# A change to a kernel

A Trainium2 kernel in raw Bass. Each change is traced through the code before it is run; then its result is given, and at the end why.

## The inputs

The reference program's inputs, by name, type and shape:

~~~text
L0_attn_x: float32 [2, 2048, 256]
L0_attn_norm_w: float32 [256]
L0_attn_in_proj_w: float32 [1024, 256]
L0_attn_conv_w: float32 [512, 4]
L0_attn_conv_b: float32 [512]
L0_attn_x_proj_w: float32 [48, 512]
L0_attn_dt_proj_w: float32 [512, 16]
L0_attn_dt_proj_b: float32 [512]
L0_attn_A_log: float32 [512, 16]
L0_attn_D: float32 [512]
L0_attn_out_proj_w: float32 [256, 512]
L0_ffn_w1_w: float32 [1024, 256]
L0_ffn_w1_s: float32 [1024]
L0_ffn_w2_w: float32 [1024, 256]
L0_ffn_w2_s: float32 [1024]
L0_ffn_h1_w: float32 [1024, 1024]
L0_ffn_h1_s: float32 [1024]
L0_ffn_h2_w: float32 [1024, 1024]
L0_ffn_h2_s: float32 [1024]
L0_ffn_w3_w: float32 [256, 1024]
L0_ffn_w3_s: float32 [256]
~~~

## The kernel

This version passes the check below. Parts that the changes do not touch are left out, as marked.

~~~python
from contextlib import ExitStack
import concourse.bass as bass
from concourse import mybir
ALU = mybir.AluOpType
ACT = mybir.ActivationFunctionType
AX = mybir.AxisListType
F32 = mybir.dt.float32
F32R = mybir.dt.float32r
I32 = mybir.dt.int32
P = 128
T = 256
TT = T // P
# ... lines 13 to 15 left out
class Steps:
    def __init__(self, sem, names):
        self.sem, self.names = sem, list(names)
        self.per_chunk = len(self.names)
    def at(self, chunk, name):
        return chunk * self.per_chunk + (2 * self.per_chunk + self.names.index(name) + 1)
    def piece(self, chunk, index):
        return chunk * (16 * self.per_chunk) + index * 16 + (2 * self.per_chunk + 1) * 16
def build(nc, x, in_proj, x_proj, dt_proj, out_proj, w1, w2, h1, h2, w3, cols, w3_s, out):
    B, L, DM = x.shape
    R, DI = dt_proj.shape
    N = (x_proj.shape[1] - R) // 2
    HID = w1.shape[1]
    CONV = 4
    DT, KM, HM = DI // P, DM // P, HID // P
    CHUNKS = B * L // T
    PER_SEQ = L // T
    assert B == 2 and PER_SEQ % 2 == 0 and N % 2 == 0 and (DT, KM, HM, TT) == (4, 2, 8, 2) and DM == T
    at, col_at = 0, {}
# ... lines 35 to 40 left out
    x_out = out.rearrange("b (c t p) d -> (b c) p t d", t=TT, p=P)
    ctx = ExitStack()
    with ctx:
        def sb(name, shape, dt=F32):
            return ctx.enter_context(nc.sbuf_tensor(name, shape, dt))
        def pb(name, shape):
            return ctx.enter_context(nc.psum_tensor(name, shape, F32))
        def sem(name):
            return ctx.enter_context(nc.semaphore(name))
        w_in = sb("w_in", [P, KM, 2 * DI])
        AT_DT, AT_C = 2 * 32, 3 * 32
        XC = AT_C + N
        w_x = sb("w_x", [P, DT, XC])
        w_dt = sb("w_dt", [AT_DT + R, DI])[AT_DT:AT_DT + R, :]
        w_out = sb("w_out", [P, DT, DM])
        w_1 = sb("w_1", [P, KM, HID], F32R)
        w_2 = sb("w_2", [P, KM, HID], F32R)
        w_h1 = sb("w_h1", [P, HM, HID], F32R)
        w_h2 = sb("w_h2", [P, HM, HID], F32R)
        w_3 = sb("w_3", [P, HM, DM], F32R)
        s_3 = sb("s_3", [P, DM])
        col = sb("col", [P, COLS])
        A = sb("A", [P, DT * N])
        ident = sb("ident", [P, P])
# ... lines 65 to 74 stand in the diff
        hn = e_sp[:, 0:2, :]
        hT = e_sp[:, 2:4, :]
        dtx = xdbl[AT_DT:AT_DT + R, :]
        all_stats = sb("stats", [P, 3, TT, 6])
        hstat, tstat, fstat = (all_stats[:, i, :, :] for i in range(3))
        moments = sb("moments", [P, 3, TT, 2])
        hmv, tmv, fmv = (moments[:, i, :, :] for i in range(3))
        hsm = sb("hsm", [P, 12, TT])
        LOADS, PER_LOAD = 8, N // 8
        Bs = sb("Bs", [P, 2, PER_LOAD, T])
        b_rows = nc.dram_tensor("b_rows", [2, N * T], F32, kind="Internal")
        acc = sb("acc", [P, TT, DI])
        S = [sb(f"S{i}", [P, DT, T]) for i in range(3)]
# ... lines 88 to 95 left out
        xt = sb("xt", [P, TT, DM])
        o = sb("o", [P, TT, DM])
        x1_both = sb("x1", [P, 2, TT, DM])
        x1 = [x1_both[:, i, :, :] for i in range(2)]
        xf_hi = sb("xf_hi", [P, KM, T], F32R)
        Rw = sb("Rw", [P, HM, T])
        Ghi = sb("Ghi", [P, HM, T], F32R)
        Glo = sb("Glo", [P, HM, T], F32R)
        xf_lo = sb("xf_lo", [P, KM, T], F32R)
        xfT_hi, xfT_lo = xf_hi[:, :, :], xf_lo[:, :, :]
        mr = [sb(f"mr{i}", [P, 2, TT]) for i in range(2)]
        tsm = sb("tsm", [P, 12, TT])
        fsm = sb("fsm", [P, 6, TT])
        SC = HID
        w_piece = sb("w_piece", [P, 2 * P])
# ... lines 111 to 114 left out
        LAYER_PIECES = HM * HM // 2
        TAIL_PIECES = 2 * HM + LAYER_PIECES
        END_PIECES = LAYER_PIECES + TT * HM
        dA = [pb(f"dA{i}", [P, 2, T]) for i in range(2)]
        sT = [pb(f"sT{i}", [P, DI]) for i in range(TT)]
        hP = [pb(f"hP{i}", [P, 2, T]) for i in range(2)]
        fP = [pb(f"fP{i}", [P, 2, T]) for i in range(2)]
        def c_(name, i, n=1):
            return col[:, col_at[name] + i:col_at[name] + i + n]
        B_ORDER = [(i + HM // 4) % (HM // 2) for i in range(HM // 2)]
        head_vec = Steps(sem("head_vec"),
                         ["x_stats", "x_aggr", "tap0", "tap1", "tap2",
                          "t1", "res", "log1p", "delta"])
        scan_vec = Steps(sem("scan_vec"),
                         [f"{k}{n}" for n in range(N) for k in ("d01_", "d23_")])
        acc_vec = Steps(sem("acc_vec"), [f"y{t}_{n}" for n in range(N) for t in range(TT)])
        tail_vec = Steps(sem("tail_vec"),
                         ["y_d0", "y_d1", "yz0", "yz1", "o_add", "o_stats", "o_aggr", "x_stats", "x_aggr", "xf_lo"] + [f"b{m}" for i in B_ORDER for m in (2 * i, 2 * i + 1)])
        end_vec = Steps(sem("end_vec"),
                        ["stats", "aggr"])
        head_act = Steps(sem("head_act"),
                         ["hn", "hT", "halo", "z0", "z1", "u0", "u1", "cbase", "silu0", "silu1",
                          "zs", "dtx", "ct", "v0", "v1", "e", "l", "first_decay"])
        decay_act = Steps(sem("decay_act"), [f"{k}{n}" for n in range(N) for k in ("e01_", "e23_")])
        carry_act = Steps(sem("carry_act"), [f"h{n}" for n in range(N)])
        tail_act = Steps(sem("tail_act"),
                         ["o_base", "o_norm", "xf", "xf_hi"] + [f"a{m}" for m in range(HM)]
                         + ["silu1", "silu0", "hi0_1", "hi0_0"] + [f"h1_{m}" for m in range(HM - 1)]
                         + ["gelu1_0", f"h1_{HM - 1}", "hi1_0", "gelu1_1", "hi1_1"])
        end_act = Steps(sem("end_act"), [f"h2_{m}" for m in range(HM - 1)]
                        + ["gelu2_0", f"h2_{HM - 1}", "hi2_0", "gelu2_1", "hi2_1", "w3", "norm"])
        head_pe = Steps(sem("head_pe"), ["hT", "z0", "z1", "u0", "u1", "xp", "cT", "d0", "d1"])
        turn_pe = Steps(sem("turn_pe"), [f"t{t}_{n}" for n in range(N) for t in range(TT)])
        tail_pe = Steps(sem("tail_pe"),
                        ["yT0", "yT1", "out", "xfT"] + [f"a{i}" for i in range(HM // 2)] + [f"b{i}" for i in B_ORDER]
                        + [f"h1_{m}" for m in range(HM)])
        end_pe = Steps(sem("end_pe"), [f"h2_{m}" for m in range(HM)] + ["w3"])
        head_pool = Steps(sem("head_pool"), ["first_rate", "X"])
        ROOT = ["minus", "w", "h", "g", "s", "sw", "n", "r", "nmr"]
        head_ln = Steps(sem("head_ln"), ["minus", "w1", "v", "w", "h", "g", "s", "sw", "n", "r", "nmr", "mr"])
        tail_ln = Steps(sem("tail_ln"), [f"{s}_{k}" for s in "ox" for k in ROOT])
        end_ln = Steps(sem("end_ln"), ROOT)
        carry_pool = Steps(sem("carry_pool"), ["low", "high"])
        scan_pool = Steps(sem("scan_pool"), [f"{k}{n}" for n in range(N) for k in ("product", "dBu")])
        tail_pool = Steps(sem("tail_pool"), ["x1", "lo0_1", "lo0_0"])
        end_pool = Steps(sem("end_pool"), ["lo1_0", "lo1_1", "lo2_0", "lo2_1", "out", "sum"])
        xh_in = Steps(sem("xh_in"), ["dma"] * 15 + ["landed"])
        xt_in = Steps(sem("xt_in"), ["dma"] * 15 + ["landed"])
        b_stored = Steps(sem("b_stored"), ["dma"] * 15 + ["landed"])
        b_in = [Steps(sem(f"b_in{i}"), range(LOADS // 2)) for i in range(2)]
        out_stored = Steps(sem("out_stored"), ["dma"] * 15 + ["landed"])
        tail_piece_in = Steps(sem("tail_piece_in"), range(TAIL_PIECES))
# ... lines 167 to 172 stand in the diff
        stage_in = [sem(f"stage_in{i}") for i in range(3)]
        stage_hi = sem("stage_hi")
# ... lines 175 to 186 left out
        def start(eng, *steps):
            for s in steps:
                eng.sem_inc(s.sem, 2 * s.per_chunk)
        def iterate(engine, body):
            body(-1, 1, head=True, prepare=True)
            body(0, 0, scan=True, head=True)
            body(1, 1, scan=True, head=True, tail=True)
            with engine.Fori(0, CHUNKS // 2 - 2) as j:
                body(j * 2 + 2, 0, scan=True, head=True, tail=True, end=True,
                     seq_start=(j * 2 == PER_SEQ - 2), j=j)
                body(j * 2 + 3, 1, scan=True, head=True, tail=True, end=True,
# ... lines 198 to 205 stand in the diff
                return []
            return [s for s in range(len(STAGES))
# ... lines 208 to 219 left out
        def ring(par, use):
            return fP[(par + USES.index(use)) % 2]
        def last_reader(c, use, tail=True, end=True):
            def reader(c, name):
# ... lines 224 to 235 left out
                return (tail_act if name[0] == "a" else tail_vec), c - 1, f"{name[0]}{2 * int(name[1:]) + 1}"
            assert len(USES) % 2 == 1
            at = USES.index(use) - 2
            while at >= 0:
                of_end = USES[at] == "w3" or USES[at].startswith("h2")
                if end if of_end else tail:
# ... lines 242 to 247 stand in the diff
            start(sp, xh_in, xt_in, out_stored, tail_piece_in, end_piece_in)
            sp.sem_inc(tail_piece_in.sem, 30 * TAIL_PIECES)
            sp.sem_inc(end_piece_in.sem, 30 * END_PIECES)
# ... lines 251 to 272 left out
            def tiles_of(layer):
                return layer.rearrange("(q k p) (m n) -> m q p k n", k=2, p=P, n=P)
            pairs = HM // 2
            piece = w_piece[:, :].rearrange("p (k n) -> p k n", k=2)
            def body(c, par, scan=False, head=False, tail=False, end=False, prepare=False,
# ... lines 278 to 314 left out
                if end:
                    sp.wait_ge(end_pool.sem, end_pool.at(c - 2, "sum"))
                    sp.dma_start(x_out[c - 2], x1[par][:, :, :]).then_inc(out_stored.sem, 16)
                if head and not (isinstance(c, int) and c + 2 >= CHUNKS):
                    sp.wait_ge(head_act.sem, head_act.at(c + 1, "hn"))
                    sp.dma_start(xh[:, :, :], x_in[c + 2]).then_inc(xh_in.sem, 16)
                if scan:
                    sp.wait_ge(tail_pool.sem, tail_pool.at(c - 1, "x1"))
                    sp.dma_start(xt[:, :, :], x_in[c]).then_inc(xt_in.sem, 16)
                if prepare:
# ... lines 325 to 334 stand in the diff
                pool.memset(consts[:, i, :], v).then_inc(carry_clear, 1)
            pool.wait_ge(carry_clear, 2 + len(CONSTS))
            pool.memset(w_x[:, :, :], 0.0).then_inc(gaps_clear, 1)
            pool.memset(ones[:, :], 1.0).then_inc(ident_made, 1)
            pool.memset(ident[:, :], 0.0).then_inc(ident_made, 1)
# ... lines 340 to 358 left out
            def normal(steps, c, mark, mv, sm, row):
                w, g, s, m = (sm[:, i, :] for i in range(row + 2, row + 6))
                names = [mark + k for k in ROOT]
                pool.tensor_tensor(m, mv[:, :, 0], minus_one, ALU.mult).then_inc(steps.sem, 1)
                pool.tensor_tensor(w, mv[:, :, 1], ln_eps, ALU.add).then_inc(steps.sem, 1)
                root(steps, c, names[1:8], w, g, s, sm[:, row, :])
                pool.tensor_tensor(sm[:, row + 1, :], m, sm[:, row, :], ALU.mult).then_inc(steps.sem, 1)
# ... lines 366 to 370 left out
                    pool.wait_ge(head_pool.sem, head_pool.at(c, "X"))
# ... lines 372 to 404 left out
                pool.wait_ge(carry_pool.sem, carry_pool.at(c, ("low", "high")[half]))
            def head_step(h, hp, hs, first):
                if hs == 3:
                    pool.wait_ge(head_vec.sem, head_vec.at(h, "x_aggr"))
# ... lines 409 to 420 left out
                    pool.wait_ge(tail_act.sem, tail_act.at(h - 2, "o_base"))
# ... lines 422 to 425 left out
                    pool.wait_ge(head_vec.sem, head_vec.at(h, "delta"))
# ... lines 427 to 445 left out
                    pool.wait_ge(tail_act.sem, tail_act.at(f, "o_norm"))
                    pool.wait_ge(out_stored.sem, out_stored.at(f - 2, "landed"))
# ... lines 448 to 458 left out
                    pool.wait_ge(end_act.sem, end_act.at(g, "w3"))
# ... lines 460 to 468 left out
            def body(c, par, scan=False, head=False, tail=False, end=False, prepare=False,
                     seq_start=None, head_seq_start=None, j=None):
                for hs in range(HALVES):
                    n = hs // 2
                    if scan and hs == 9:
                        carry_in(c, 1, False if seq_start is None else seq_start)
                    if end and hs == 13:
                        end_step(c - 2, par, hs)
                    if tail and hs in (5, 7):
                        tail_step(c - 1, 1 - par, hs)
                    if scan and hs % 2 == 1 and n + 2 < N:
                        front(c, par, n + 2)
                    if end and hs != 13:
                        end_step(c - 2, par, hs)
                    if tail and hs not in (5, 7):
                        tail_step(c - 1, 1 - par, hs)
                    if head:
                        head_step(c + 1, 1 - par, hs, prepare if head_seq_start is None else head_seq_start)
# ... lines 487 to 495 stand in the diff
            def products(dst, lhs, rhs, k):
                for i in range(k):
                    mm = pe.matmul(dst, lhs(i), rhs(i), start=(i == 0), stop=(i == k - 1))
                return mm
            def split_products(dst, w, cols_, hi, lo, ks, used, landed, chunk, piece, second=None):
                last = len(ks) - 1
                if piece is not None and second is not None:
                    pe.wait_ge(*second)
# ... lines 504 to 521 left out
            def turn(c, par, n, t):
                if t == 0:
                    pe.wait_ge(scan_vec.sem, scan_vec.at(c, f"d23_{n}"))
                if n > 0:
                    pe.wait_ge(acc_vec.sem, acc_vec.at(c, f"y{t}_{n - 1}"))
                else:
                    pe.wait_ge(acc_vec.sem, acc_vec.at(c - 1, f"y{t}_{N - 1}"))
                for d in range(DT):
                    mm = pe.transpose(sT[t][:, d * P:(d + 1) * P], S[slot(par, n)][:, d, t * P:(t + 1) * P],
                                      ident[:, :])
                mm.then_inc(turn_pe.sem, 1)
# ... lines 533 to 535 left out
                    pe.wait_ge(head_vec.sem, head_vec.at(h - 1, "delta"))
# ... lines 537 to 577 left out
                    pe.wait_ge(tail_vec.sem, tail_vec.at(f, "xf_lo"))
# ... lines 579 to 586 left out
            def hidden1(f, fp, m, stream):
                second = None
                if m == 0:
                    pe.wait_ge(tail_pool.sem, tail_pool.at(f, "lo0_1"))
                    second = tail_pool.sem, tail_pool.at(f, "lo0_0")
                steps, chunk, name = last_reader(f + 1, f"h1_{m}")
                pe.wait_ge(steps.sem, steps.at(chunk, name))
                piece = 2 * HM + m * (HM // 2)
                split_products(ring(1 - fp, f"h1_{m}")[:, 0, :], w_h1, slice(m * P, (m + 1) * P), Ghi, Glo,
                               [(k + HM // 2) % HM for k in range(HM)],
                               tail_piece_used, tail_piece_in, f, piece if stream else None, second).then_inc(tail_pe.sem, 1)
# ... lines 598 to 629 left out
            def tail_step(f, fp, hs):
# ... lines 631 to 641 left out
                    pe.wait_ge(tail_vec.sem, tail_vec.at(f, "yz1"))
# ... lines 643 to 648 left out
                if hs == 12:
                    pe.wait_ge(tail_act.sem, tail_act.at(f, "xf"))
# ... lines 651 to 656 left out
                    mm.then_inc(tail_pe.sem, 1)
                parts = {15: (0, (0, 1)), 16: (0, (2, 3)), 17: (1, B_ORDER[:2]), 20: (1, B_ORDER[2:])}
                if hs in parts:
                    which, some = parts[hs]
                    with pe.If(some_lo[0] != 0):
                        for i in some:
                            branch(f, fp, which, i, True)
                    with pe.Else():
                        for i in some:
# ... lines 666 to 672 stand in the diff
                            hidden1(f, fp, m, True)
                    with pe.Else():
                        for m in some:
                            hidden1(f, fp, m, False)
            def end_step(g, gp, hs, tail):
# ... lines 678 to 687 left out
            def body(c, par, scan=False, head=False, tail=False, end=False, prepare=False,
                     seq_start=None, head_seq_start=None, j=None):
                for hs in range(HALVES):
# ... lines 691 to 705 left out
                    for s in stages_at(c, hs - 1):
                        pe.wait_ge(stage_marked, s + 1)
                        for i in range(2):
                            mm = pe.matmul(counts, ones[:, :], staging[s % 3][:, i * 2 * T:(i + 1) * 2 * T],
                                           start=(s == 0 and i == 0), stop=(s == len(STAGES) - 1 and i == 1))
                        mm.then_inc(stage_counted, 1)
                    if isinstance(c, int) and c == 1 and hs == 0:
# ... lines 713 to 721 stand in the diff
            act.preload_act_table_set(LN_EXP)
            act.activation(A[:, :], c_("A_log", 0, DT * N), ACT.Exp).then_inc(A_made, 1)
# ... lines 724 to 726 left out
            def round_stage(s):
# ... lines 728 to 730 left out
                act.copy(w[:, k:k + n, :], staging[s % 3].rearrange("p (k n) -> p k n", k=n)).then_inc(stage_hi, 1)
# ... lines 732 to 754 left out
                    act.wait_ge(b_stored.sem, b_stored.at(h, "landed"))
# ... lines 756 to 763 left out
            def normed(dst, src, sm, r):
                for t in range(TT):
                    a = act.activation(dst[:, t, :], src[:, t, :], ACT.Identity,
                                       scale=sm[:, r, t:t + 1], bias=sm[:, r + 1, t:t + 1])
                return a
# ... lines 769 to 818 left out
                    act.wait_ge(b_stored.sem, b_stored.at(h - 1, "landed"))
# ... lines 820 to 864 left out
            def tail_step(f, fp, hs):
                if hs == 2:
                    act.wait_ge(xt_in.sem, xt_in.at(f, "landed"))
                    act.wait_ge(end_pool.sem, end_pool.at(f - 2, "sum"))
                    normed(o, xt, mr[fp], 0).then_inc(tail_act.sem, 1)
                if hs == 6:
                    act.wait_ge(tail_ln.sem, tail_ln.at(f, "o_nmr"))
# ... lines 872 to 878 left out
                if hs in (16, 17):
                    if hs == 16:
                        act.wait_ge(end_pool.sem, end_pool.at(f - 1, "lo2_1"))
                    for i in (2 * hs - 32, 2 * hs - 31):
                        act.wait_ge(tail_pe.sem, tail_pe.at(f, f"a{i}"))
                        for t in range(2):
                            m = 2 * i + t
                            act.activation(Rw[:, m, :], ring(1 - fp, f"a{i}")[:, t, :], ACT.Copy,
                                           scale=c_("w1_s", m)).then_inc(tail_act.sem, 1)
                if hs in (20, 22):
                    half = 1 if hs == 20 else 0
                    rows = slice(half * HM // 2, (half + 1) * HM // 2)
                    if hs == 20:
# ... lines 892 to 903 stand in the diff
                    round_half(f, tail_act, "gelu1_0", 0)
                    gelu(f, tail_act, f"h1_{m}", 1)
                    act.preload_act_table_set(LN_EXP)
            def scaled(c, steps, products, name, m, bank, scale):
                act.wait_ge(products.sem, products.at(c, name))
                act.activation(Rw[:, m, :], bank[:, 0, :], ACT.Copy, scale=scale).then_inc(steps.sem, 1)
            def gelu(c, steps, done, half):
                rows = slice(half * HM // 2, (half + 1) * HM // 2)
                act.wait_ge(steps.sem, steps.at(c, done))
# ... lines 913 to 939 left out
            def body(c, par, scan=False, head=False, tail=False, end=False, prepare=False,
                     seq_start=None, head_seq_start=None, j=None):
                for hs in range(HALVES):
                    n = hs // 2
                    if scan and hs % 2 == 0 and n > 0:
                        keep(c, par, n - 1)
                    if tail and hs == 0:
                        keep(c - 1, 1 - par, N - 1)
                    if scan and hs % 4 == 0 and hs < 24:
                        load_B(c, par, 2 + hs // 4)
                    if scan and n + 1 < N:
                        front(c, par, n + 1, hs % 2)
                    if head and hs >= HALVES - 2:
                        front(c + 1, 1 - par, 0, hs % 2)
                    if end:
                        end_step(c - 2, par, hs)
                    if tail:
                        tail_step(c - 1, 1 - par, hs)
                    if head:
                        head_step(c + 1, 1 - par, hs, prepare if head_seq_start is None else head_seq_start)
                    if hs == 18:
                        silus(c + 1, 1 - par, c - 1, 1 - par, head, tail)
# ... lines 962 to 970 stand in the diff
            def mark_stage(s):
                w, src, k = STAGES[s]
                n = SC // src.shape[1]
# ... lines 974 to 976 left out
            def stats(steps, c, names, src, stat, mv):
                for t in range(TT):
                    a = dve.bn_stats(stat[:, t, :], src[:, t, :])
                a.then_inc(steps.sem, 1)
                dve.wait_ge(steps.sem, steps.at(c, names[0]))
                dve.memset(gate[:, :], 0.0)
                for t in range(TT):
                    a = dve.bn_aggr(mv[:, t, :], stat[:, t, :])
                a.then_inc(steps.sem, 1)
# ... lines 986 to 994 left out
            def gather(c, par, n, t):
                dve.wait_ge(turn_pe.sem, turn_pe.at(c, f"t{t}_{n}"))
                y, w = acc[:, t, :], CT[par][:, t, n:n + 1]
                if n == 0:
                    dve.wait_ge(head_act.sem, head_act.at(c, "ct"))
                    dve.wait_ge(tail_pe.sem, tail_pe.at(c - 1, "yT1"))
                    a = dve.tensor_scalar(y, sT[t][:, :], w, None, ALU.mult)
                else:
                    dve.wait_ge(acc_vec.sem, acc_vec.at(c, f"y{t}_{n - 1}"))
                    a = dve.scalar_tensor_tensor(y, sT[t][:, :], w, y, ALU.mult, ALU.add)
                a.then_inc(acc_vec.sem, 1)
# ... lines 1006 to 1078 left out
            def body(c, par, scan=False, head=False, tail=False, end=False, prepare=False,
                     seq_start=None, head_seq_start=None, j=None):
                for hs in range(HALVES):
# ... lines 1082 to 1107 left out
                    if isinstance(c, int) and c == 0 and hs == HALVES - 1:
                        dve.wait_ge(stage_counted, len(STAGES))
                        dve.tensor_reduce(inexact[:, 0:1], counts, AX.X, ALU.add).then_inc(flag_set, 1)
                        dve.wait_ge(flag_set, 1)
# ... lines 1112 to 1117 stand in the diff
    from concourse import mybir as _mybir
    from concourse.bass_utils import run_bass_kernel_spmd as _run
    p = 128
    a = {k: _np.asarray(v) for k, v in inputs.items()}
    A, F = "L0_attn_", "L0_ffn_"
# ... lines 1123 to 1137 left out
    args = [nc.dram_tensor(k, v.shape, _mybir.dt.from_np(v.dtype), kind="ExternalInput").ap()
            for k, v in arrays.items()]
    args.append(nc.dram_tensor("out_0", a[A + "x"].shape, _mybir.dt.float32, kind="ExternalOutput").ap())
# ... lines 1141 to 1143 left out
~~~

## The check

Each version is built for the chip and then run in the instruction-level simulator with its race detector on. The run must end, and the outputs must be finite and agree with the reference within bounds. A version can fail by a data race, a semaphore race, a deadlock, NaN or inf, wrong values, a read of memory that it has not written, or a refusal by the build. The simulator fills memory that was never written with NaN and refuses most reads of bytes that still belong to an earlier tile.

## Change 1, to the kernel above

~~~diff
--- before.py
+++ after.py
@@ -65,10 +65,12 @@
         ones = sb("ones", [P, 1])
         xh = sb("xh", [P, TT, DM])
         u_ext = sb("u_ext", [P, DT, CONV - 1 + T])
-        uc = [sb(f"uc{i}", [P, DT, T]) for i in range(2)]
-        z = [sb(f"z{i}", [P, DT, T]) for i in range(2)]
-        delta = [sb(f"delta{i}", [P, DT, T]) for i in range(2)]
-        X = [sb(f"X{i}", [P, DT, T]) for i in range(2)]
+        with ExitStack() as until_last:
+            uc, z, delta, X = ([until_last.enter_context(nc.sbuf_tensor(f"{k}0", [P, DT, T], F32))]
+                               for k in ("uc", "z", "delta", "X"))
+        last_set = [sb(f"last{i}", [P, DT, T], F32R) for i in range(4)]
+        for k, tiles in zip(("uc", "z", "delta", "X"), (uc, z, delta, X)):
+            tiles.append(sb(f"{k}1", [P, DT, T]))
         xdbl = sb("xdbl", [XC, T])
         CT = [sb(f"CT{i}", [P, TT, N]) for i in range(2)]
         e_sp = sb("e_sp", [P, DT, T])
@@ -167,6 +169,28 @@
         tail_piece_used = Steps(sem("tail_piece_used"), range(TAIL_PIECES))
         end_piece_in = Steps(sem("end_piece_in"), range(END_PIECES))
         end_piece_used = Steps(sem("end_piece_used"), range(END_PIECES))
+        M = range(HM)
+        last_pe = Steps(sem("last_pe"),
+                        ["yT0", "yT1", "out0", "out1"] + [f"e2_{m}" for m in M[:7]] + ["xfT", "e2_7", "e3"]
+                        + [f"{k}{m}" for m in M for k in "ab"] + [f"f1_{m}" for m in M] + [f"f2_{m}" for m in M]
+                        + ["f3_0", "f3_1"])
+        last_act = Steps(sem("last_act"),
+                         ["o_base", "e1_low", "e1_hi_low", "e1_mid", "e1_hi_mid"]
+                         + [f"e1_{k}{m}" for m in (6, 7) for k in "gh"] + ["e2_g0", "e2_h0", "o_norm"]
+                         + [f"e2_{k}{m}" for m in (1, 2, 3) for k in "gh"] + ["xf"]
+                         + [f"e2_{k}{m}" for m in (4, 5, 6) for k in "gh"] + ["xf_hi", "e2_g7", "e2_h7", "ab_g0"]
+                         + [s for m in M[1:] for s in (f"ab_g{m}", f"ab_h{m - 1}")] + ["ab_h7"]
+                         + [f"f{i}_{k}{m}" for i in (1, 2) for m in M for k in "gh"])
+        last_vec = Steps(sem("last_vec"),
+                         ["y_d0", "y_d1", "yz0", "yz1", "e1_lo6", "e1_lo7", "o_add", "o_stats", "o_aggr", "e2_lo0",
+                          "x1", "x_stats", "x_aggr"] + [f"e2_lo{m}" for m in range(1, 7)] + ["xf_lo", "e2_lo7", "ab_p0"]
+                         + [s for m in M[1:] for s in (f"ab_p{m}", f"ab_lo{m - 1}")]
+                         + ["ab_lo7", "e_scaled", "e_stats", "e_aggr", "f1_lo0", "f1_lo1", "e_norm", "e_sum"]
+                         + [f"f1_lo{m}" for m in M[2:]] + [f"f2_lo{m}" for m in M]
+                         + ["f_scaled", "f_stats", "f_aggr", "f_norm0", "f_sum0", "f_norm1", "f_sum1"])
+        last_pool = Steps(sem("last_pool"), ["e1_lo_low", "e1_lo_mid"])
+        last_ln = Steps(sem("last_ln"), [f"{s}_{k}" for s in "oxef" for k in ROOT])
+        last_stored = sem("last_stored")
         cols_in = sem("cols_in")
         small_in = sem("small_in")
         late_in = sem("late_in")
@@ -198,8 +222,6 @@
                      head_seq_start=(j * 2 == PER_SEQ - 4))
             body(CHUNKS - 2, 0, scan=True, head=True, tail=True, end=True)
             body(CHUNKS - 1, 1, scan=True, tail=True, end=True)
-            body(CHUNKS, 0, tail=True, end=True)
-            body(CHUNKS + 1, 1, end=True)
         HALVES = 2 * N
         def stages_at(c, hs):
             if not isinstance(c, int) or c > 0:
@@ -242,6 +264,32 @@
                     return reader(c, USES[at])
                 at -= 2
             return reader(c - 1, USES[at + len(USES)])
+        LAST = CHUNKS - 1
+        def is_last(f):
+            return isinstance(f, int) and f == LAST - 1
+        LAST_USES = ([f"e2_{m}" for m in M[:7]] + ["xfT", "e2_7"] + [f"{k}{m}" for m in M for k in "ab"]
+                     + [f"f1_{m}" for m in M] + [f"f2_{m}" for m in M])
+        LAST_BANKS = ([sT[t][:, :].rearrange("p (a b) -> p a b", a=2) for t in range(TT)]
+                      + [dA[i][:, :, :] for i in range(2)])
+        def last_bank(use):
+            return LAST_BANKS[LAST_USES.index(use) % 4]
+        def last_free(use):
+            i = LAST_USES.index(use) - 4
+            if i < 0:
+                return (last_vec, "o_add") if i >= -2 else (last_vec, "yz1")
+            name = LAST_USES[i]
+            if name == "xfT":
+                return last_vec, "xf_lo"
+            if name[0] == "b":
+                return last_vec, f"ab_p{name[1]}"
+            if name[0] == "a":
+                return last_act, f"ab_g{name[1]}"
+            return last_act, f"{name[:3]}h{name[3]}"
+        def last_hi(second, k):
+            return last_set[2 + k // DT][:, k % DT, :] if second else Ghi[:, k, :]
+        def last_lo(second, k):
+            return last_set[k // DT][:, k % DT, :] if second else Glo[:, k, :]
+        e_out, f_out = e_sp[:, 0:2, :], e_sp[:, 2:4, :]
         block = ctx.enter_context(nc.Block())
         @block.sync
         def _(sp):
@@ -325,10 +373,41 @@
                     for s in range(3, len(STAGES)):
                         load_stage(s)
             iterate(sp, body)
-            sp.wait_ge(out_stored.sem, out_stored.at(CHUNKS - 1, "landed"))
+            def stream_end(g):
+                with sp.Fori(0, HM) as m:
+                    for q in range(pairs):
+                        sp.wait_ge(tail_piece_used.sem, tail_piece_used.at(g, TAIL_PIECES - 1))
+                        sp.wait_ge(end_piece_used.sem, end_piece_used.at(g, 0) - 1 + q + m * pairs)
+                        sp.dma_start(piece, tiles_of(h2)[m, q]).then_inc(end_piece_in.sem, 16)
+                for t in range(TT):
+                    with sp.Fori(0, HM) as k:
+                        sp.wait_ge(end_piece_used.sem, end_piece_used.at(g, 0) - 1 + LAYER_PIECES + t * HM + k)
+                        sp.dma_start(w_piece[:, :], w3.rearrange("(k p) n -> k p n", p=P)[k])\
+                          .then_inc(end_piece_in.sem, 16)
+            with sp.If(some_lo[0] != 0):
+                stream_end(LAST - 1)
+                with sp.Fori(0, HM) as m:
+                    for i, w in enumerate((w1, w2)):
+                        sp.wait_ge(end_piece_used.sem, end_piece_used.at(LAST - 1, END_PIECES - 1))
+                        sp.wait_ge(tail_piece_used.sem, tail_piece_used.at(LAST, 0) - 1 + i + m * 2)
+                        sp.dma_start(piece, tiles_of(w)[m, 0]).then_inc(tail_piece_in.sem, 16)
+                with sp.Fori(0, HM) as m:
+                    for q in range(pairs):
+                        sp.wait_ge(tail_piece_used.sem, tail_piece_used.at(LAST, 2 * HM) - 1 + q + m * pairs)
+                        sp.dma_start(piece, tiles_of(h1)[m, q]).then_inc(tail_piece_in.sem, 16)
+                stream_end(LAST)
+            with sp.Else():
+                sp.nop()
+            sp.wait_ge(last_vec.sem, last_vec.at(0, "e_sum"))
+            sp.dma_start(x_out[LAST - 1], x1[0][:, :, :]).then_inc(last_stored, 16)
+            for t in range(TT):
+                sp.wait_ge(last_vec.sem, last_vec.at(0, f"f_sum{t}"))
+                sp.dma_start(x_out[LAST][:, t, :], x1[1][:, t, :]).then_inc(last_stored, 16)
+            sp.wait_ge(out_stored.sem, out_stored.at(LAST - 2, "landed"))
+            sp.wait_ge(last_stored, 16 * (1 + TT))
         @block.gpsimd
         def _(pool):
-            start(pool, head_ln, tail_ln, end_ln, head_pool, carry_pool, scan_pool, tail_pool, end_pool)
+            start(pool, last_pool, last_ln, head_ln, tail_ln, end_ln, head_pool, carry_pool, scan_pool, tail_pool, end_pool)
             pool.memset(carry[:, :, :], 0.0).then_inc(carry_clear, 1)
             pool.memset(zeros[:, :], 0.0).then_inc(carry_clear, 1)
             for i, v in enumerate(CONSTS):
@@ -487,9 +566,23 @@
                     if head and hs >= HALVES - 2:
                         front(c + 1, 1 - par, hs - (HALVES - 2))
             iterate(pool, body)
+            for name, rows, dst, free in (("low", slice(0, 4), last_set[0][:, :, :], (tail_vec, "yz1")),
+                                          ("mid", slice(4, 6), last_set[1][:, 0:2, :], (tail_pe, "out"))):
+                pool.wait_ge(last_act.sem, last_act.at(0, f"e1_hi_{name}"))
+                pool.wait_ge(free[0].sem, free[0].at(LAST - 1, free[1]))
+                hi = last_set[2][:, :, :] if name == "low" else last_set[3][:, 0:2, :]
+                pool.tensor_tensor(dst, Rw[:, rows, :], hi.bitcast(F32), ALU.subtract).then_inc(last_pool.sem, 1)
+            pool.wait_ge(last_vec.sem, last_vec.at(0, "o_aggr"))
+            normal(last_ln, 0, "o_", tmv, tsm, 0)
+            pool.wait_ge(last_vec.sem, last_vec.at(0, "x_aggr"))
+            normal(last_ln, 0, "x_", tmv, tsm, 6)
+            pool.wait_ge(last_vec.sem, last_vec.at(0, "e_aggr"))
+            normal(last_ln, 0, "e_", fmv, fsm, 0)
+            pool.wait_ge(last_vec.sem, last_vec.at(0, "f_aggr"))
+            normal(last_ln, 0, "f_", hmv, hsm, 0)
         @block.tensor
         def _(pe):
-            start(pe, head_pe, turn_pe, tail_pe, end_pe, tail_piece_used, end_piece_used)
+            start(pe, last_pe, head_pe, turn_pe, tail_pe, end_pe, tail_piece_used, end_piece_used)
             pe.wait_ge(ident_made, 3)
             pe.wait_ge(small_in, 16 * SMALL)
             some_lo = [None]
@@ -666,7 +759,7 @@
                             branch(f, fp, which, i, False)
                 if hs in (22, 23):
                     keep_warm(f, fp, 6)
-                if 24 <= hs:
+                if 24 <= hs < (HALVES - 2 if is_last(f) else HALVES):
                     some = (hs - 24,)
                     with pe.If(some_lo[0] != 0):
                         for m in some:
@@ -713,9 +806,131 @@
                         pe.wait_ge(flag_set, 2)
                         some_lo[0] = pe.value_load(some_inexact[0:1, 0:1], min_val=0, max_val=1)
             iterate(pe, body)
+            def both(stream, plain):
+                with pe.If(some_lo[0] != 0):
+                    stream()
+                with pe.Else():
+                    plain()
+            def wait_last(steps, name):
+                pe.wait_ge(steps.sem, steps.at(0, name))
+            def streamed(dst, ks, second, used, landed, chunk, piece):
+                for k in range(ks):
+                    if k % 2 == 0:
+                        pe.wait_ge(landed.sem, landed.piece(chunk, piece + k // 2))
+                    part = w_piece[:, (k % 2) * P:(k % 2 + 1) * P]
+                    hi, lo = ((xfT_hi[:, k, :], xfT_lo[:, k, :]) if ks == KM
+                              else (last_hi(second, k), last_lo(second, k)))
+                    pe.matmul(dst, part, hi.bitcast(F32), start=(k == 0), stop=False)
+                    mm = pe.matmul(dst, part, lo.bitcast(F32), start=False, stop=(k == ks - 1))
+                    if k % 2 == 1:
+                        mm.then_inc(used.sem, 1)
+                pe.wait_ge(used.sem, used.at(chunk, piece + ks // 2 - 1))
+                return pe.nop()
+            def layer_tile(name, w, m, second, ready, used, landed, chunk, piece):
+                dst = last_bank(name)[:, 0, :]
+                wait_last(*last_free(name))
+                def stream():
+                    if m == 0:
+                        for r in ready.values():
+                            wait_last(*r)
+                    streamed(dst, HM, second, used, landed, chunk, piece).then_inc(last_pe.sem, 1)
+                def plain():
+                    for k in range(HM):
+                        if m == 0 and k in ready:
+                            wait_last(*ready[k])
+                        part = w[:, k, m * P:(m + 1) * P]
+                        pe.matmul(dst, part, last_hi(second, k), start=(k == 0), stop=False)
+                        mm = pe.matmul(dst, part, last_lo(second, k), start=False, stop=(k == HM - 1))
+                    mm.then_inc(last_pe.sem, 1)
+                both(stream, plain)
+            def branch_tile(which, m):
+                name = f"{'ab'[which]}{m}"
+                dst = last_bank(name)[:, 0, :]
+                wait_last(*last_free(name))
+                def stream():
+                    streamed(dst, KM, False, tail_piece_used, tail_piece_in, LAST, 2 * m + which)\
+                        .then_inc(last_pe.sem, 1)
+                def plain():
+                    for k in range(KM):
+                        part = (w_1, w_2)[which][:, k, m * P:(m + 1) * P]
+                        pe.matmul(dst, part, xfT_hi[:, k, :], start=(k == 0), stop=False)
+                        mm = pe.matmul(dst, part, xfT_lo[:, k, :], start=False, stop=(k == KM - 1))
+                    mm.then_inc(last_pe.sem, 1)
+                both(stream, plain)
+            def last_layer(g, banks, second, ready, signals):
+                def stream():
+                    for r in ready.values():
+                        wait_last(*r)
+                    for t in range(TT):
+                        tok = slice(t * P, (t + 1) * P)
+                        for k in range(HM):
+                            piece = LAYER_PIECES + t * HM + k
+                            pe.wait_ge(end_piece_in.sem, end_piece_in.piece(g, piece))
+                            pe.matmul(banks[t], last_hi(second, k)[:, tok].bitcast(F32), w_piece[:, :],
+                                      start=(k == 0), stop=False)
+                            pe.matmul(banks[t], last_lo(second, k)[:, tok].bitcast(F32), w_piece[:, :],
+                                      start=False, stop=(k == HM - 1)).then_inc(end_piece_used.sem, 1)
+                        pe.wait_ge(end_piece_used.sem, end_piece_used.at(g, LAYER_PIECES + t * HM + HM - 1))
+                        if t in signals:
+                            pe.nop().then_inc(last_pe.sem, 1)
+                def plain():
+                    for t in range(TT):
+                        tok = slice(t * P, (t + 1) * P)
+                        for k in range(HM):
+                            if t == 0 and k in ready:
+                                wait_last(*ready[k])
+                            pe.matmul(banks[t], last_hi(second, k)[:, tok], w_3[:, k, :],
+                                      start=(k == 0), stop=False)
+                            mm = pe.matmul(banks[t], last_lo(second, k)[:, tok], w_3[:, k, :],
+                                           start=False, stop=(k == HM - 1))
+                        if t in signals:
+                            mm.then_inc(last_pe.sem, 1)
+                both(stream, plain)
+            for t in range(TT):
+                turn(LAST, 1, N - 1, t)
+            for i in range(2):
+                pe.wait_ge(head_vec.sem, head_vec.at(LAST, "delta"))
+                for t in range(TT):
+                    pe.wait_ge(acc_vec.sem, acc_vec.at(LAST, f"y{t}_{N - 1}"))
+                    for d in range(2):
+                        mm = pe.transpose(hP[i][:, d, t * P:(t + 1) * P],
+                                          acc[:, t, (2 * i + d) * P:(2 * i + d + 1) * P], ident[:, :])
+                mm.then_inc(last_pe.sem, 1)
+            for m in (HM - 2, HM - 1):
+                both(lambda: hidden1(LAST - 1, 0, m, True), lambda: hidden1(LAST - 1, 0, m, False))
+            wait_last(last_vec, "yz1")
+            for t in range(TT):
+                products(dA[t][:, 0, :], lambda k: z[1][:, k, t * P:(t + 1) * P],
+                         lambda k: w_out[:, k, :], DT).then_inc(last_pe.sem, 1)
+            e1_ready = {0: (last_pool, "e1_lo_low"), 4: (last_pool, "e1_lo_mid"),
+                        6: (last_vec, "e1_lo6"), 7: (last_vec, "e1_lo7")}
+            for m in range(HM):
+                if m == HM - 1:
+                    wait_last(last_act, "xf")
+                    wait_last(*last_free("xfT"))
+                    for k in range(KM):
+                        for t in range(TT):
+                            mm = pe.transpose(last_bank("xfT")[:, k, t * P:(t + 1) * P],
+                                              o[:, t, k * P:(k + 1) * P], ident[:, :])
+                    mm.then_inc(last_pe.sem, 1)
+                layer_tile(f"e2_{m}", w_h2, m, True, e1_ready, end_piece_used, end_piece_in,
+                           LAST - 1, m * (HM // 2))
+            wait_last(last_act, "e1_h7")
+            last_layer(LAST - 1, [fP[0][:, t, :] for t in range(TT)], False, {k: (last_vec, f"e2_lo{k}") for k in range(HM)}, (1,))
+            wait_last(last_vec, "xf_lo")
+            for m in range(HM):
+                branch_tile(0, m)
+                branch_tile(1, m)
+            for m in range(HM):
+                layer_tile(f"f1_{m}", w_h1, m, True, {k: (last_vec, f"ab_lo{k}") for k in range(HM)},
+                           tail_piece_used, tail_piece_in, LAST, 2 * HM + m * (HM // 2))
+            for m in range(HM):
+                layer_tile(f"f2_{m}", w_h2, m, False, {k: (last_vec, f"f1_lo{k}") for k in range(HM)},
+                           end_piece_used, end_piece_in, LAST, m * (HM // 2))
+            last_layer(LAST, [fP[1][:, 0, :], hP[0][:, 0, :]], True, {k: (last_vec, f"f2_lo{k}") for k in range(HM)}, (0, 1))
         @block.scalar
         def _(act):
-            start(act, head_act, decay_act, carry_act, tail_act, end_act, b_stored, b_in[0], b_in[1])
+            start(act, last_act, head_act, decay_act, carry_act, tail_act, end_act, b_stored, b_in[0], b_in[1])
             for landed in b_in:
                 act.sem_inc(landed.sem, 30 * (LOADS // 2))
             act.wait_ge(cols_in, 16)
@@ -892,12 +1107,12 @@
                         act.wait_ge(end_pe.sem, end_pe.at(f - 1, "w3"))
                     act.wait_ge(tail_vec.sem, tail_vec.at(f, f"b{(half + 1) * HM // 2 - 1}"))
                     act.copy(Ghi[:, rows, :], Rw[:, rows, :]).then_inc(tail_act.sem, 1)
-                if 25 <= hs < 32:
+                if 25 <= hs < (31 if is_last(f) else 32):
                     m = hs - 25
                     if m == 0:
                         act.wait_ge(tail_pool.sem, tail_pool.at(f, "lo0_0"))
                     scaled(f, tail_act, tail_pe, f"h1_{m}", m, ring(1 - fp, f"h1_{m}"), c_("h1_s", m))
-                if hs == 31:
+                if hs == 31 and not is_last(f):
                     m = HM - 1
                     gelu(f, tail_act, f"h1_{HM // 2 - 1}", 0)
                     scaled(f, tail_act, tail_pe, f"h1_{m}", m, ring(1 - fp, f"h1_{m}"), c_("h1_s", m))
@@ -962,9 +1177,60 @@
                     for s in stages_at(c, hs):
                         round_stage(s)
             iterate(act, body)
+            def wait_last(steps, name):
+                act.wait_ge(steps.sem, steps.at(0, name))
+            def gelu_tile(done, layer, m, bank, scale, second):
+                act.wait_ge(*done)
+                act.activation(Rw[:, m, :], bank, ACT.Gelu, scale=scale).then_inc(last_act.sem, 1)
+                act.activation(last_hi(second, m), bank, ACT.Gelu, scale=scale).then_inc(last_act.sem, 1)
+            def e2(m):
+                if m == 0:
+                    act.wait_ge(tail_pe.sem, tail_pe.at(LAST - 1, f"h1_{HM - 1}"))
+                    wait_last(last_pool, "e1_lo_mid")
+                    wait_last(last_vec, "e1_lo7")
+                gelu_tile((last_pe.sem, last_pe.at(0, f"e2_{m}")), "e2", m, last_bank(f"e2_{m}")[:, 0, :],
+                          c_("h2_s", m), False)
+            act.wait_ge(xt_in.sem, xt_in.at(LAST, "landed"))
+            act.wait_ge(end_pool.sem, end_pool.at(LAST - 2, "sum"))
+            normed(o, xt, mr[1], 0).then_inc(last_act.sem, 1)
+            act.wait_ge(scan_pool.sem, scan_pool.at(LAST - 1, f"dBu{N - 1}"))
+            for name, a, b, dst in (("low", 0, 4, last_set[2][:, :, :]), ("mid", 4, 6, last_set[3][:, 0:2, :])):
+                act.wait_ge(tail_act.sem, tail_act.at(LAST - 1, f"h1_{b - 1}"))
+                act.activation(Rw[:, a:b, :], Rw[:, a:b, :], ACT.Gelu).then_inc(last_act.sem, 1)
+                wait_last(last_act, f"e1_{name}")
+                act.copy(dst, Rw[:, a:b, :]).then_inc(last_act.sem, 1)
+            for m in (6, 7):
+                gelu_tile((tail_pe.sem, tail_pe.at(LAST - 1, f"h1_{m}")), "e1", m, ring(1, f"h1_{m}")[:, 0, :],
+                          c_("h1_s", m), True)
+            e2(0)
+            wait_last(last_ln, "o_nmr")
+            normed(o, o, tsm, 0).then_inc(last_act.sem, 1)
+            for m in (1, 2, 3):
+                e2(m)
+            wait_last(last_ln, "x_nmr")
+            normed(o, x1[1], tsm, 6).then_inc(last_act.sem, 1)
+            for m in (4, 5, 6):
+                e2(m)
+            wait_last(last_pe, "xfT")
+            act.copy(xfT_hi, last_bank("xfT")[:, :, :]).then_inc(last_act.sem, 1)
+            e2(7)
+            wait_last(last_vec, "e2_lo7")
+            for m in range(HM + 1):
+                if m < HM:
+                    wait_last(last_pe, f"a{m}")
+                    act.activation(Rw[:, m, :], last_bank(f"a{m}")[:, 0, :], ACT.Silu,
+                                   scale=c_("w1_s", m)).then_inc(last_act.sem, 1)
+                if m > 0:
+                    wait_last(last_vec, f"ab_p{m - 1}")
+                    act.copy(last_hi(True, m - 1), Rw[:, m - 1, :]).then_inc(last_act.sem, 1)
+            for i, scale in ((1, "h1_s"), (2, "h2_s")):
+                wait_last(last_vec, "ab_lo7" if i == 1 else "f1_lo7")
+                for m in range(HM):
+                    gelu_tile((last_pe.sem, last_pe.at(0, f"f{i}_{m}")), f"f{i}", m,
+                              last_bank(f"f{i}_{m}")[:, 0, :], c_(scale, m), i == 2)
         @block.vector
         def _(dve):
-            start(dve, head_vec, scan_vec, acc_vec, tail_vec, end_vec)
+            start(dve, last_vec, head_vec, scan_vec, acc_vec, tail_vec, end_vec)
             for half in range(2):
                 dve.memset(dA[half][:, :, :], 0.0).then_inc(gaps_zero, 1)
             dve.wait_ge(cols_in, 16)
@@ -1112,6 +1378,85 @@
                         dve.tensor_scalar(some_inexact[:, :], inexact[:, 0:1], 0.0, None,
                                           ALU.is_gt).then_inc(flag_set, 1)
             iterate(dve, body)
+            def wait_last(steps, name):
+                dve.wait_ge(steps.sem, steps.at(0, name))
+            def low_tile(layer, m, second):
+                wait_last(last_act, f"{layer}_h{m}")
+                dve.tensor_tensor(last_lo(second, m), Rw[:, m, :], last_hi(second, m).bitcast(F32),
+                                  ALU.subtract).then_inc(last_vec.sem, 1)
+            def scaled_out(dst, banks, name):
+                for t in range(TT):
+                    wait_last(last_pe, name[t])
+                    a = dve.tensor_tensor(dst[:, t, :], banks[t], s_3[:, :], ALU.mult)
+                a.then_inc(last_vec.sem, 1)
+            gather(LAST, 1, N - 2, 1)
+            gather(LAST, 1, N - 1, 0)
+            gather(LAST, 1, N - 1, 1)
+            for i in range(2):
+                wait_last(last_pe, f"yT{i}")
+                for d in (2 * i, 2 * i + 1):
+                    y = hP[i][:, d % 2, :]
+                    a = dve.scalar_tensor_tensor(y, uc[1][:, d, :], c_("D", d), y, ALU.mult, ALU.add)
+                a.then_inc(last_vec.sem, 1)
+            for i in range(2):
+                wait_last(last_vec, f"y_d{i}")
+                dve.tensor_tensor(z[1][:, 2 * i:2 * i + 2, :], hP[i][:, :, :], z[1][:, 2 * i:2 * i + 2, :],
+                                  ALU.mult).then_inc(last_vec.sem, 1)
+            for m in (6, 7):
+                low_tile("e1", m, True)
+            wait_last(last_act, "o_base")
+            for t in range(TT):
+                wait_last(last_pe, f"out{t}")
+                a = dve.tensor_tensor(o[:, t, :], dA[t][:, 0, :], o[:, t, :], ALU.add)
+            a.then_inc(last_vec.sem, 1)
+            wait_last(last_vec, "o_add")
+            stats(last_vec, 0, ("o_stats", "o_aggr"), o, tstat, tmv)
+            low_tile("e2", 0, False)
+            wait_last(last_act, "o_norm")
+            dve.wait_ge(out_stored.sem, out_stored.at(LAST - 2, "landed"))
+            dve.tensor_tensor(x1[1][:, :, :], xt[:, :, :], o[:, :, :], ALU.add).then_inc(last_vec.sem, 1)
+            wait_last(last_vec, "x1")
+            stats(last_vec, 0, ("x_stats", "x_aggr"), x1[1], tstat, tmv)
+            for m in range(1, 7):
+                low_tile("e2", m, False)
+            wait_last(last_act, "xf_hi")
+            dve.tensor_tensor(xfT_lo, last_bank("xfT")[:, :, :], xfT_hi.bitcast(F32),
+                              ALU.subtract).then_inc(last_vec.sem, 1)
+            low_tile("e2", 7, False)
+            wait_last(last_pe, "e2_7")
+            for m in range(HM + 1):
+                if m < HM:
+                    wait_last(last_act, f"ab_g{m}")
+                    wait_last(last_pe, f"b{m}")
+                    dve.scalar_tensor_tensor(Rw[:, m, :], last_bank(f"b{m}")[:, 0, :], c_("w2_s", m), Rw[:, m, :],
+                                             ALU.mult, ALU.mult).then_inc(last_vec.sem, 1)
+                if m > 0:
+                    low_tile("ab", m - 1, True)
+            scaled_out(e_out, [fP[0][:, t, :] for t in range(TT)], ("e3", "e3"))
+            wait_last(last_vec, "e_scaled")
+            stats(last_vec, 0, ("e_stats", "e_aggr"), e_out, fstat, fmv)
+            for m in (0, 1):
+                low_tile("f1", m, False)
+            wait_last(last_ln, "e_nmr")
+            for t in range(TT):
+                a = dve.tensor_scalar(e_out[:, t, :], e_out[:, t, :], fsm[:, 0, t:t + 1], fsm[:, 1, t:t + 1],
+                                      ALU.mult, ALU.add)
+            a.then_inc(last_vec.sem, 1)
+            wait_last(last_vec, "e_norm")
+            dve.tensor_tensor(x1[0][:, :, :], x1[0][:, :, :], e_out[:, :, :], ALU.add).then_inc(last_vec.sem, 1)
+            for m in range(2, HM):
+                low_tile("f1", m, False)
+            for m in range(HM):
+                low_tile("f2", m, True)
+            scaled_out(f_out, [fP[1][:, 0, :], hP[0][:, 0, :]], ("f3_0", "f3_1"))
+            wait_last(last_vec, "f_scaled")
+            stats(last_vec, 0, ("f_stats", "f_aggr"), f_out, hstat, hmv)
+            wait_last(last_ln, "f_nmr")
+            for t in range(TT):
+                dve.tensor_scalar(f_out[:, t, :], f_out[:, t, :], hsm[:, 0, t:t + 1], hsm[:, 1, t:t + 1],
+                                  ALU.mult, ALU.add).then_inc(last_vec.sem, 1)
+                wait_last(last_vec, f"f_norm{t}")
+                dve.tensor_tensor(x1[1][:, t, :], x1[1][:, t, :], f_out[:, t, :], ALU.add).then_inc(last_vec.sem, 1)
 def kernel(**inputs):
     import numpy as _np
     import concourse.bacc as _bacc
~~~

### Trace

1. Hunks in order.
- Allocation: set 0 of `uc, z, delta, X` is freed at once; four F32R `last_set` tiles follow, then set 1.
- New semaphores `last_pe, last_act, last_vec, last_pool, last_ln, last_stored`.
- `iterate` loses `body(CHUNKS, ...)` and `body(CHUNKS + 1, ...)`.
- Helpers: `last_bank` rotates over `sT[0], sT[1], dA[0], dA[1]`; `last_free`, `last_hi`, `last_lo`; `e_out, f_out` in `e_sp`.
- SP epilogue: weight streams, three stores, final waits.
- Pool: start, epilogue writing `last_set[0..1]`, four `normal` calls.
- PE: `h1_6, h1_7` leave the body for f = LAST-1; epilogue.
- ACT: hs 31 is dropped for f = LAST-1; epilogue.
- DVE: start, epilogue.

2. Aliasing. Freed space is taken in order, so `last0..3` lie on `uc0, z0, delta0, X0`, with the same total. The build hands out only LAST = odd, so set 0 belongs to chunk LAST-1. Pool writes `last_set[0]` after `tail_vec yz1` and `last_set[1][0:2]` after `tail_pe out` of LAST-1. ACT writes `last_set[2..3]` after `scan_pool dBu{N-1}` of LAST-1, and its own reads of `delta0` are earlier decay steps. DVE writes `last_set[1][2:4]` after `e1_h6`, which follows `tail_pe h1_6`, later than `out`. Every `last_set` row is written under its own name before it is read: rows 0-3, 4-5, then 6 and 7. Set 0 is not read afterwards; the epilogue uses `uc[1], z[1]`.

3. Counts against names. `start` adds `2*per_chunk` and `at(0, name)` adds index+1. `last_pe` order: yT0, yT1, out0, out1, e2_0..6, xfT, e2_7, e3, a/b pairs, f1, f2, f3_0, f3_1. This matches. `last_act`: o_base, four e1 steps, g/h for 6 and 7, e2_0, o_norm, e2_1..3, xf, e2_4..6, xf_hi, e2_7, ab_g0, then g_m and h_{m-1}, ab_h7, f tiles. This matches. `last_vec` matches through `f_sum1`, with each `stats` giving two. Whether `normal` gives nine increments rests on `root`, which is left out. `last_stored` has a single wait, at the full 48.

4. Dropped steps. `tail_pe` at LAST-1 still receives `h1_6, h1_7` from `hidden1` in the epilogue, with no other `tail_pe` increment between. Those calls wait on `last_reader(LAST, "h1_6")`, two uses back, so `h1_4` and `h1_5` of `tail_act`. ACT runs hs 25..30, m = 0..5, and both are met. `tail_act h1_{b-1}` = h1_3 and h1_5 are met too.

5. Deferred scan work. PE adds `turn(LAST, 1, N-1, t)`. DVE adds `gather` for (N-2, 1), (N-1, 0), (N-1, 1). The loop lines that fix which gathers are deferred are left out. The turn for t=1 waits for `y1_{N-2}`, which is DVE's first epilogue step and, of other engines' steps, needs only `t1_{N-2}`. No cycle arises. ACT's `keep(LAST, ..., N-1)` goes with the removed body; no printed epilogue line waits on `carry_act`.

6. Can `sT` be reused too early? `e2_0` takes `sT[0]` and `e2_1` takes `sT[1]`; i = -4 and -3 give `yz1`, which DVE issues after its gathers and after `yT` waited on `acc_vec`. `e2_2, e2_3` take `dA`, i = -2 and -1 give `o_add`, the reader of `out0/out1`. The `out` products into `dA` wait on `yz1`, downstream of all DVE scans. In `o_add`, DVE reads `dA[0]` while PE writes `dA[1]`, a different bank.

7. Rotation. Indices: e2_0..6 = 0..6, xfT 7, e2_7 8, a0 9, b0 10, and on to b7 24, f1_0 25. `xfT` uses bank 3 after `e2_h3`. a0 waits e2_h5, b0 e2_h6, a1 `xf_lo`, b1 e2_h7, a2 ab_g0, b2 ab_p0. `name[:3]+"h"+name[3]` gives "e2_h5", a valid name. `_h` is the later of two ACT reads in a FIFO queue. On the xfT bank, DVE waits for `xf_hi`, so ACT and DVE do not overlap. On `hP[i]`, `y_d{i}` precedes `yz{i}` by a wait, and `f3_1` into `hP[0]` comes after `f2_lo`.

8. `Rw` hand-offs. e2(0) waits for `e1_lo_mid` and `e1_lo7` before it overwrites rows. The ab phase waits `e2_lo7`, f1 waits `ab_lo7`, f2 waits `f1_lo7`. `low_tile` waits on `_h{m}`, which completes after `_g{m}` on the same ACT queue. The in-place Gelu on rows 0..5 follows `h1_3` and `h1_5`.

9. `Ghi/Glo` against PE reads. e2 writes follow `tail_pe h1_7`. f1 writes need `e3` complete: ACT waits `last_pe f1_m`, beyond `e3`, and the Trainium skill, "TensorE: Matmul & The Clock Gate", states that matmuls complete in program order. `last_set` against e2 reads: `ab_h0` follows `ab_p0`, and DVE waits `e2_7` and `b0`. f2 writes to `last_set` follow `f2_m`, later than f1_7.

10. Deadlock? PE `e2_0` needs `e1_lo7`, which comes from ACT `e1_h7` and PE `h1_7`, already issued. PE `xfT` needs ACT `xf`, which needs `x_nmr`, `x_aggr`, `e2_lo0` and e2(1..3), all issued earlier. ACT e2(4..6) need only earlier PE steps. DVE `e_norm` needs Pool `e_`, which needs `e_aggr`, earlier. No cycle was found.

11. `o`, `x1`, `e_sp`, `hsm`. `o_base` waits on `xt_in` and `end_pool sum` of LAST-2, as in the body. `o_norm` follows `o_aggr` through Pool. `xf` overwrites `o` after `x_nmr`, later than the `x1` read. `x1[1]` waits `out_stored(LAST-2)`. `x1[0]` is updated after `e_norm`, long after the tail of LAST-1. `e_sp` and `hsm` are free, since the last body has no head. `fP[0]` for e3 waits `e1_h7`, so both ring banks are read. `fP[1]` for f3_0 comes later.

12. Operand rules. Each DVE instruction has at most one PSUM tensor input: `y` appears twice in `scalar_tensor_tensor(y, uc, D, y)`, once as input. Pool touches SBUF only. F32R writes from ACT and DVE are new in places, notably Gelu straight into an F32R tile from PSUM. The Trainium skill does not say whether that output dtype is restricted; this stays open. `lo` = `Rw` minus `hi`, both from the same Gelu, so the split sums correctly. ACT Gelu and Silu run without a printed preload; the Trainium skill, "ScalarE: Activation LUTs", states that the compiler back end places loads where needed.

13. Stream branch. `streamed` waits on `used` before its `nop`, so the increment follows completion. The order of pieces on SP is end(LAST-1), a/b interleaved `2*m+i`, h1, end(LAST), the same as PE's consumption. The SP body still streams h1_6 and h1_7 pieces for LAST-1, consumed at the start of PE's epilogue without waiting on SP's epilogue. The loop's piece order is left out.

14. Weighing. No printed line yields a certain fault. The riskiest new access is the ACT copy into `last_set[2]` over `delta0`, closed by `act.wait_ge(scan_pool.sem, scan_pool.at(LAST - 1, f"dBu{N - 1}"))`. The open points are the F32R Gelu output and same-engine ordering without waits, such as `g` before `h`. The forecast is a pass.

Verdict before the run: it passes the check (chance of passing: 60 in 100).

### Result

The version passed the check.

## Why change 1 passed

A near version failed with a data race:

~~~text
PsumBankConflict: PSUM bank conflict (core 0): DVE READ(dA0) and the earlier PE WRITE(dA0) both use PSUM bank 0, partitions 0-31, and nothing orders them: the earlier instruction is PE instruction #8188 and engine DVE is only synchronized with PE instructions through #8184.
Prior Instruction I-10479 :  PE Matmult out=[dt.float32@dA0_set+256:[[512, 128], [1, 256]]] in=[dt.float32@w_out_set+768:[[1024, 128], [1, 256]], dt.float32@z1_set+896:[[1024, 128], [1, 128]]] start_tensor_calc=False stop_tensor_calc=True tile_size=(128, 128) tile_position=(0, 0)  update:S[last_pe]++1
[cut]
~~~

From that version to this one (the hunks that bear on the fault; 7 others are left out):

~~~diff
--- before.py
+++ after.py
@@ -270,5 +270,6 @@
         LAST_USES = ([f"e2_{m}" for m in M[:7]] + ["xfT", "e2_7"] + [f"{k}{m}" for m in M for k in "ab"]
                      + [f"f1_{m}" for m in M] + [f"f2_{m}" for m in M])
-        LAST_BANKS = [dA[1][:, :, :]] + [sT[t][:, :].rearrange("p (a b) -> p a b", a=2) for t in range(TT)] + [dA[0][:, :, :]]
+        LAST_BANKS = ([sT[t][:, :].rearrange("p (a b) -> p a b", a=2) for t in range(TT)]
+                      + [dA[i][:, :, :] for i in range(2)])
         def last_bank(use):
             return LAST_BANKS[LAST_USES.index(use) % 4]
@@ -276,5 +277,5 @@
             i = LAST_USES.index(use) - 4
             if i < 0:
-                return (last_vec, "o_add") if i == -1 else (last_vec, "yz1")
+                return (last_vec, "o_add") if i >= -2 else (last_vec, "yz1")
             name = LAST_USES[i]
             if name == "xfT":
@@ -900,5 +901,5 @@
             wait_last(last_vec, "yz1")
             for t in range(TT):
-                products(dA[0][:, t, :], lambda k: z[1][:, k, t * P:(t + 1) * P],
+                products(dA[t][:, 0, :], lambda k: z[1][:, k, t * P:(t + 1) * P],
                          lambda k: w_out[:, k, :], DT).then_inc(last_pe.sem, 1)
             e1_ready = {0: (last_pool, "e1_lo_low"), 4: (last_pool, "e1_lo_mid"),
@@ -1407,5 +1408,5 @@
             for t in range(TT):
                 wait_last(last_pe, f"out{t}")
-                a = dve.tensor_tensor(o[:, t, :], dA[0][:, t, :], o[:, t, :], ALU.add)
+                a = dve.tensor_tensor(o[:, t, :], dA[t][:, 0, :], o[:, t, :], ALU.add)
             a.then_inc(last_vec.sem, 1)
             wait_last(last_vec, "o_add")
@@ -1432,5 +1433,5 @@
                 if m > 0:
                     low_tile("ab", m - 1, True)
-            scaled_out(e_out, fP[0], ("e3", "e3"))
+            scaled_out(e_out, [fP[0][:, t, :] for t in range(TT)], ("e3", "e3"))
             wait_last(last_vec, "e_scaled")
             stats(last_vec, 0, ("e_stats", "e_aggr"), e_out, fstat, fmv)
~~~

The most fragile place is PSUM bank sharing where PE signals once per token half. `dA0` is `[P, 2, T]` fp32: 2 × 256 × 4 = 2048 bytes per partition, one bank. The near version wrote both halves into it with `products(dA[0][:, t, :], ...)`. Of PE's steps, DVE's add for t = 0 waits only on `out0`, so nothing ordered its read of columns 0..255 against the `out1` group's write at `dA0_set+256`. The message names that write, I-10479 into `dA0` from `w_out` and `z1`, with DVE synchronized through #8184 and not #8188. The difference of 4 equals `DT` matmuls.

The rule comes from the message and from the Trainium skill, "PSUM — Partial Sum Buffer": two engines on one bank and quadrant collide even at disjoint columns, with an error status and wrong data.

This version writes and reads `dA[t][:, 0, :]`, one bank per half. Because `dA[1]` now holds `out1`, both `dA` banks must wait for `o_add` before reuse; `LAST_BANKS` puts them at indices 2 and 3 and `i >= -2` supplies that wait.

`f3_0` and `f3_1` are also signalled and awaited per half (the near version's lines for them are not printed); here they go to separate banks, `fP[1][:, 0, :]` and `hP[0][:, 0, :]`. `fP[0]` keeps both halves because `scaled_out` waits on `e3`, signalled only after t = 1. The pass settles nothing about the chip.

The trace in hindsight. Step 6 decided it: "DVE reads `dA[0]` while PE writes `dA[1]`, a different bank", with `o_add` guarding `e2_2` and `e2_3`. The twin case was closed only in part: steps 7 and 11 checked earlier users of `hP[0]` and `fP[1]` but never stated that `f3_0` and `f3_1` lie in separate banks, nor that `fP[0]` is read only after `e3`. Step 14 named the `last_set[2]` aliasing as riskiest, not bank sharing. Steps 2 (placement of freed space), 3 (`root`), 4 (`USES` and `reader`), 5 and 13 rested on a guess or left-out lines. The pass settles, for build and simulator, the F32R Gelu output and `g` before `h`.

To carry over. When a change makes PE signal once per slice of a PSUM tile and a reader waits per slice, compute the tile's bytes per partition: slices inside one 2 KiB bank and quadrant need separate banks, a wait on the last slice's signal, or a wait by PE for the slice's reader before it writes the next slice. After moving a slice to another bank, recheck the wait that frees that bank for its next writer.
